# A change to a kernel

A Trainium2 kernel in Tile. Each change is traced through the code before it is run; then its result is given, and at the end why.

## The inputs

From the reference program:

~~~python
kernel_name = 'mk_gnn_resnorm_d1_gnn_r8_2b60a8'
~~~

The reference program's inputs, by name, type and shape:

~~~text
x: float32 [1250, 512]
src: int32 [40000]
dst: int32 [40000]
edge_attr_3: float32 [40000, 3]
edge_weight: float32 [40000]
L0_gnn_W1: float32 [128, 128]
L0_gnn_b1: float32 [128]
L0_gnn_W2: float32 [20, 384]
L0_gnn_b2: float32 [384]
L0_gnn_W3: float32 [128, 384]
L0_gnn_b3: float32 [384]
L0_gnn_U: float32 [128, 128]
L0_gnn_V: float32 [128, 128]
L0_gnn_Wu1: float32 [256, 128]
L0_gnn_bu1: float32 [128]
L0_gnn_Wu2: float32 [128, 384]
L0_gnn_bu2: float32 [384]
~~~

## The kernel

This version passes the check below. Parts that the changes do not touch are left out, as marked.

~~~python
import itertools
import math
from contextlib import ExitStack
import numpy as np
import concourse.bass as bass
import concourse.tile as tile
from concourse import mybir
from concourse._compat import with_exitstack
F32 = mybir.dt.float32
F16 = mybir.dt.float16
BF16 = mybir.dt.bfloat16
F32R = mybir.dt.float32r
# ... lines 13 to 17 left out
P = 128
C = 128
V = 3 * C
R_CUT = 1.4415
N_RBF = 20
# ... lines 23 to 29 left out
CHUNK = 512
# ... lines 31 to 45 left out
def by_component(ap):
    return ap.rearrange("p (k c) -> p k c", k=3)
# ... lines 48 to 71 left out
):
    nc = tc.nc
    n_nodes, width = x.shape
    n_edges = src.shape[0]
    NB = -(-n_nodes // P)
# ... lines 77 to 80 left out
    sh = Shared()
    sh.x, sh.src, sh.dst, sh.edge_attr, sh.edge_weight, sh.out = (
        x, src, dst, edge_attr, edge_weight, out,
    )
    sh.n_nodes, sh.width, sh.n_edges, sh.NB, sh.tail = n_nodes, width, n_edges, NB, tail
    sh.NCH, sh.NGR, sh.NCP = NCH, NGR, NCP
    const = ctx.enter_context(tc.tile_pool(name="const", bufs=1))
    fields = ctx.enter_context(tc.tile_pool(name="fields", bufs=1))
    sh.counts = fields.tile([P, NB, NGR * GSPAN + REACH - GSPAN], F16, name="counts")
    edges = sh.counts.rearrange("s a n -> s (a n)")[:NCP, : 10 * CHUNK].bitcast(F32)
    sh.att_r, sh.src_r, sh.wgt_r = (
        edges[:, a * CHUNK : (a + n) * CHUNK] for a, n in ((0, 3), (3, 1), (4, 1))
    )
# ... lines 94 to 98 left out
    rest = n_edges - full * CHUNK
    unfilled = full // 32 * 32
    def load_edges(t, ap, per=1):
# ... lines 102 to 104 left out
        if rest:
            nc.sync.dma_start(
                t[full : full + 1, : rest * per], flat[n:].rearrange("(o e) -> o e", o=1)
            )
    def numbers(shape, pattern, base, step, name):
        t = const.tile(shape, F32, name=name)
        nc.gpsimd.iota(
            t, pattern=pattern, base=base, channel_multiplier=step,
# ... lines 113 to 130 left out
    sh.nodes = const.tile([P, NB * width], F32, name="nodes")
    sh.xt = sh.nodes.rearrange("p (b f) -> p b f", f=width)
# ... lines 133 to 136 left out
    assert all(0 <= inside - (SHARE * c - MARGIN) < WIN for c in range(full, NCP))
# ... lines 138 to 144 left out
    sh.more = const.tile([P, 3 * size], F32, name="more")
    sh.rooms = [
        t[:, k * size : (k + 1) * size].rearrange("p (t f) -> p t f", t=CPG)
        for t, n in ((sh.more, 3), (sh.nodes, 2)) for k in range(n)
    ]
# ... lines 150 to 154 left out
    of_s = slice(V, width)
    load_inner(nc.scalar, of_s, 1)
    sh.w1_sb = load(nc.sync, w1, [C, C], "w1_sb")
    load_inner(nc.scalar, of_s, 5)
    nc.scalar.activation(warm, warm, AF.Silu)
    for b0 in (1, 5):
        load_inner(nc.gpsimd, slice(0, V), b0)
    load_outer(nc.gpsimd, slice(0, V))
    sh.b1_sb = load(nc.sync, b1.rearrange("(p o) -> p o", o=1), [C, 1], "b1_sb")
    first_last = slice(0, 3, 2)
    three = bias_f.rearrange("(r q) f -> r q f", q=32)[:, 0, :]
    nc.sync.dma_start(three[:, :V], b3.rearrange("(o f) -> o f", o=1).to_broadcast([3, V]))
    sh.w3_sb = load(nc.sync, w3, [C, V], "w3_sb")
# ... lines 168 to 170 left out
    ident = const.tile([P, P], F32)
    nc.vector.tensor_scalar(ident, diff, 0.0, None, op0=ALU.is_equal)
    sh.ones_r = const.tile([BIAS_ROWS, P], BF16, name="ones_r")
# ... lines 174 to 197 left out
    sh.w2_sb = w2_sb
    sh.b3, sh.bu2 = b3, bu2
    nc.gpsimd.tensor_scalar(half_n, half_n, 0.5, None, op0=ALU.mult)
    sh.sel = const.tile([P, 2, P], F32, name="sel")
    for k in range(2):
        nc.gpsimd.tensor_scalar(sh.sel[:, k, :], lane, place[:, k : k + 1], None, op0=ALU.is_equal)
    sh.number = const.tile([P, 2 * P], F16, name="number")
    nc.gpsimd.iota(
        sh.number, pattern=[[1, 2 * P]], base=0, channel_multiplier=0,
        allow_small_or_imprecise_dtypes=True,
    )
    sh.basis = const.tile([P, TPC * CPG, FEAT], F32, name="basis")
    nc.gpsimd.memset(sh.basis[:, :, N_RBF:], 0.0)
    nc.gpsimd.memset(sh.basis[:, :, N_RBF], 1.0)
    sh.node_x = const.tile([P, width], F32, name="node_x")
    nc.gpsimd.memset(sh.node_x, 0.0)
    nc.gpsimd.memset(sh.att_r[unfilled:, :], 0.0)
    sh.shifts = const.tile([P, 16], F32, name="shifts")
    for k, shift in enumerate((MAGIC, -MAGIC, NORM, -0.5 + 0.5 / LOW, -0.5 + 0.5 / P)):
        nc.gpsimd.memset(sh.shifts[:, k : k + 1], shift)
    sh.ones, sh.ident, sh.lane, sh.part, sh.half_n = ones, ident, lane, part, half_n
    sh.carried = fields.tile([P, NGR, TPC * CPG, CARRY], F32, name="carried")
    sh.attr, sh.local = sh.carried[:, :, :, :3], sh.carried[:, :, :, 3]
    sh.weight = fields.tile([P, NGR, TPC * CPG], F32, name="weight")
    sh.src_i = fields.tile([P, NGR, TPC * CPG], I32, name="src_i")
    sh.src_f = fields.tile([P, NGR, TPC * CPG], F32, name="src_f")
    sh.table1 = tc.dram_tile([NB * P, V + 2 * C], F32, name="table1")
    sh.table2 = tc.dram_tile([NB * P, width], F32, name="table2")
    def by_tile(ps, t, col, per, to, bufs):
        turn_tiles(ps.tile([P, TPC, P], F32, name="tp", bufs=bufs), t, col, per, to)
    def turn_tiles(tp, t, col, per, to):
        view = t.rearrange("c (i e k) -> c i e k", i=TPC, k=per)
        for i in range(TPC):
            nc.tensor.transpose(tp[:, i, :NCP], view[:, i, :, col], ident[:NCP, :NCP])
        nc.scalar.copy(
# ... lines 233 to 235 left out
    sh.turn_tiles = turn_tiles
    sh.h_t = const.tile([C, NB * P], F32, name="h_t")
    by_block = sh.h_t.rearrange("c (b p) -> c b p", p=P)
    def turn_s(blocks):
        tp = ps_front.tile([P, 4 * P], F32, name="xs", bufs=2)
        for k, b in enumerate(blocks):
            nc.tensor.transpose(tp[:, k * P : (k + 1) * P], sh.xt[:, b, V:], ident)
        n = len(blocks) * P
        s_t = front.tile([C, 4 * P], F32, name="s_t", bufs=3)
        nc.scalar.copy(s_t[:, :n], tp[:, :n])
        return s_t[:, :n]
    def inner_layer(s_t, blocks):
        step = blocks[1] - blocks[0]
        hp = ps_front.tile([C, 4 * P], F32, name="pp", bufs=4)[:, : len(blocks) * P]
        nc.tensor.matmul(hp, sh.w1_sb, s_t, start=True, stop=True)
        nc.scalar.activation(
            by_block[:, blocks[0] : blocks[-1] + 1 : step, :],
            hp.rearrange("c (b p) -> c b p", p=P), AF.Silu, bias=sh.b1_sb,
        )
    sh.bias = const.tile([BIAS_ROWS, V + 2 * C], BF16, name="bias")
    def part_bias(engine, cols):
# ... lines 257 to 261 left out
        low_row = slice(BIAS_ROWS - 1, BIAS_ROWS)
# ... lines 263 to 276 left out
    assert NB == 10
# ... lines 278 to 280 left out
    part_bias(nc.vector, slice(0, V))
    local_r = front.tile([NCP, CHUNK], F32)
    nc.gpsimd.tensor_scalar(local_r, dst_r, share, None, op0=ALU.subtract)
    nc.gpsimd.tensor_scalar(sh.src_r, sh.src_r.bitcast(I32), float(MARGIN), None, op0=ALU.add)
# ... lines 285 to 321 left out
    part_bias(nc.gpsimd, slice(V, V + 2 * C))
    load_edges(sh.att_r, edge_attr, 3)
    sh.u_sb = load(nc.sync, u, [C, C], "u_sb")
    sh.v_sb = load(nc.sync, v, [C, C], "v_sb")
    sh.wu1_sb = load(nc.sync, wu1.rearrange("(h p) f -> p h f", p=C), [C, 2, C], "wu1_sb")
    sh.bu1_sb = load(nc.sync, bu1.rearrange("(p o) -> p o", o=1), [C, 1], "bu1_sb")
    sh.wu2_sb = load(
        nc.sync, wu2.rearrange("p (h c) -> p h c", c=C)[:, first_last, :], [C, 2, C], "wu2_sb"
    )
# ... lines 331 to 339 left out
def by_sixteen(n):
    whole = n // 16 * 16
    return [(first, end) for first, end in ((0, whole), (whole, n)) if end > first]
def load_nodes(engine, sh, to, first, end, cols, at=0):
    low, high, node = places(sh, first)
    if end > first + 1:
        n = P * (end - first)
        engine.dma_start(
            to[:, first - at : end - at, cols],
# ... lines 349 to 353 left out
def turns(nc, rbf, r, half_n, n):
# ... lines 355 to 363 left out
    whole = rbf.tile([P, n, N_RBF + 1], F32, name="whole")
    nc.vector.tensor_scalar(whole, turn, MAGIC, MAGIC, op0=ALU.add, op1=ALU.subtract)
    nc.vector.tensor_sub(turn, turn, whole)
# ... lines 367 to 383 left out
def second_table(tc, sh):
    nc = tc.nc
    NB, width, x1, ident = sh.NB, sh.width, sh.x1, sh.ident
    with tc.tile_pool(name="upd1", bufs=1) as one, tc.tile_pool(
        name="upd2", bufs=1
    ) as two, tc.tile_pool(name="ps_upd", bufs=1, space=PSUM) as ps_upd:
# ... lines 390 to 395 left out
        for b in range(NB):
            tp = ps_upd.tile([P, 4, P], F32, name="tp", bufs=2)
            for i in range(4):
                nc.tensor.transpose(tp[:, i, :], x1[:, b, i * C : (i + 1) * C], ident)
            x_t = two.tile([P, 3, P], F32)
            nc.vector.tensor_copy(x_t, tp[:, :3, :])
            nc.scalar.copy(s_t[:, b, :], tp[:, 3, :])
# ... lines 403 to 410 left out
            nc.scalar.copy(vu[:, b, :], vu_p.rearrange("p i c -> p (i c)"))
# ... lines 412 to 417 left out
            nc.scalar.copy(vv[:, b, :], vv_flat)
# ... lines 419 to 424 left out
        for b in range(NB):
            np_ = ps_upd.tile([P, P], F32, name="tp", bufs=2)
            nc.tensor.transpose(np_, length[:, b, :], ident)
# ... lines 428 to 432 left out
            h_t = two.tile([C, P], F32)
            nc.scalar.activation(h_t, hp, AF.Silu, bias=sh.bu1_sb)
            sp = ps_upd.tile([P, 2, C], F32)
            nc.tensor.matmul(
                sp.rearrange("p h c -> p (h c)"),
                h_t, sh.wu2_sb.rearrange("p h c -> p (h c)"), start=True, stop=True,
# ... lines 439 to 470 left out
def first_table(tc, sh):
    nc = tc.nc
    NB = sh.NB
    with tc.tile_pool(name="node1", bufs=1) as one, tc.tile_pool(
        name="node2", bufs=2
    ) as two, tc.tile_pool(name="ps_node", bufs=2, space=PSUM) as ps_node:
        s_t = one.tile([C, NB * P], F32)
        h_t = one.tile([C, NB * P], F32)
        for b0 in range(0, NB, 4):
            n = min(4, NB - b0)
            cols = slice(b0 * P, (b0 + n) * P)
            tp = ps_node.tile([P, 4 * P], F32)
            for b in range(n):
                nc.tensor.transpose(tp[:, b * P : (b + 1) * P], sh.xt[:, b0 + b, V:], sh.ident)
# ... lines 485 to 487 left out
            nc.scalar.activation(h_t[:, cols], hp[:, : n * P], AF.Silu, bias=sh.b1_sb)
        for b in range(NB):
            pp = ps_node.tile([P, V], F32)
            nc.tensor.matmul(pp, sh.ones_r, sh.bias[:, :V], start=True, stop=False)
            nc.tensor.matmul(pp, h_t[:, b * P : (b + 1) * P], sh.w3_sb, start=False, stop=True)
            table_row(nc, sh, pp, b, two.tile([P, V + 2 * C], F32, name="row"))
def table_row(nc, sh, pp, b, row):
    nc.scalar.copy(row[:, V:], pp[:, C:])
# ... lines 496 to 501 left out
def windowed(tc, sh):
    nc = tc.nc
    NB, NGR, NCH, width = sh.NB, sh.NGR, sh.NCH, sh.width
    lane, ident = sh.lane, sh.ident
# ... lines 506 to 508 left out
    EPG = TPC * CPG
    CASTS = 2
    FADES = 4
    assert NP == PARTS * LOW and P == 2 * GSPAN and WIN == 2 * SHARE and NGR == 2 * NB
    assert NB * width == 2 * CPG * (V + 2 * C)
    assert LOW == 2 * P and PARTS * REACH <= BANK and sh.n_nodes + MARGIN <= NP
# ... lines 515 to 521 left out
    NT = len(batches)
    def tiles(g, i):
        return [j for j in range(CPG) if lanes(g, i, j)]
    def runs(g, i):
# ... lines 526 to 531 left out
        return [(slice(js[0], js[-1] + 1), len(js), lanes(g, i, js[0])) for js in out]
# ... lines 533 to 542 left out
    ) as pool, tc.manual_schedule(), ExitStack() as banks:
# ... lines 544 to 579 left out
        def split_sources(step):
            if step == 0:
# ... lines 582 to 599 left out
        sums = {1: pool.tile([P, width], F32, name="sums_1", bufs=2)}
        def work():
            return ps_work.tile([P, BANK], F32, name="work")
# ... lines 603 to 626 left out
        def make_turns(g, n, part):
# ... lines 628 to 635 left out
            elif part in (1, 2):
                for k in range(part - 1, min(part, n)):
                    cols = slice(k * N_RBF * EPG, (k + 1) * N_RBF * EPG)
                    at_whole = width + k * N_RBF * EPG
                    whole = sh.h_t[:, at_whole : at_whole + N_RBF * EPG]
                    nc.vector.tensor_scalar(
                        whole, args[:, cols], MAGIC, MAGIC, op0=ALU.add, op1=ALU.subtract
                    )
                    nc.vector.tensor_sub(args[:, cols], args[:, cols], whole)
# ... lines 645 to 648 left out
        def spare_columns(links):
            spare = links[:, PARTS * REACH :]
            assert N_RBF + FADES * EPG <= BANK - PARTS * REACH
            nc.scalar.copy(spare[:, :N_RBF], sh.half_n)
            halves.append(spare[:, :N_RBF])
            return spare[:, N_RBF : N_RBF + FADES * EPG]
        def bring_fades(g):
            n = min(FADES, NGR - g) * EPG
            nc.scalar.copy(fades_at[:, :n], fade[:, g * EPG : g * EPG + n])
            for k in range(0, n, EPG):
                fading[g + k // EPG] = fades_at[:, k : k + EPG]
        def make_basis(g):
            nc.vector.tensor_mul(
                basis[:, :, :N_RBF],
                turn[:, (g + 1) % 2 if g else 0],
                fading.pop(g)[:, :, None].to_broadcast([P, EPG, N_RBF]),
            )
        def turn_basis(g):
            tp = work()
            for i in range(TPC):
                nc.tensor.transpose(
                    tp[:, i * P : (i + 1) * P],
                    basis[:, i * CPG : (i + 1) * CPG, :].rearrange("p t f -> p (t f)"), ident,
                )
            turned[g] = pool.tile([P, TPC, P], F32, name="basis_t", bufs=2)
            nc.scalar.copy(turned[g].rearrange("p i e -> p (i e)"), tp)
# ... lines 675 to 732 left out
        def edge_factors(t):
            g, i = batches[t]
            for j in tiles(g, i):
                rows = slice(j * FEAT, j * FEAT + N_RBF + 1)
# ... lines 737 to 741 left out
        def messages(t):
            g, i = batches[t]
            msg = rows_of.pop(t)
# ... lines 745 to 775 left out
        def add_messages(t):
# ... lines 777 to 779 left out
            agg, msg, js = aggs[g], msgs.pop(t), tiles(g, i)
            for j in js:
                nc.tensor.matmul(
                    agg[j * WIN : (j + 1) * WIN, :], hots[t][:, j, :],
                    msg[:, j, :width], start=(i == 0), stop=False, skip_group_check=True,
                )
            for c in range(3):
                for j in js:
                    nc.tensor.matmul(
                        agg[j * WIN : (j + 1) * WIN, c * C : (c + 1) * C],
                        spread[t][:, j, c, :], msg[:, j, width:],
                        start=False, stop=(i == last_tile(g, j) and c == 2),
                        skip_group_check=True,
                    )
        def count_links(t):
            g, i = batches[t]
            if i == 0:
                adjs[g] = all_links
            adj, one, pair, js = adjs[g], onehots.pop(t), pairs.pop(t), tiles(g, i)
            to = adj[:, : PARTS * REACH].rearrange("s (p n) -> s p n", n=REACH)
            if i == 0 and g:
                nc.tensor.matmul(
                    to[:, :, : REACH - GSPAN], ident, passed.pop(g),
                    start=True, stop=False, skip_group_check=True,
                )
            for j in js:
                m = lanes(g, i, j)
                at = j * SHARE
                nc.tensor.matmul(
                    to[:, :, at : at + WIN], one[:m, j, :],
                    pair[:m, j, :].rearrange("e (p n) -> e p n", n=WIN),
                    start=(i == 0 and j == js[0] and g == 0), stop=(i == last_tile(g, j)),
                    skip_group_check=True,
                )
        def close_group(g):
            agg, rows = aggs.pop(g), group_rows(g)
            if g % 2 == 0:
                assert rows == P
                sums[g] = pool.tile([P, width], F32, name="sums_0", bufs=1)
                nc.scalar.copy(sums[g], agg)
            else:
                own = min(rows, KEPT)
                nc.scalar.copy(sums[g][:own, :], agg[:own, :])
            if g < NGR - 1:
                close_links(g)
            if g % 2 and g + 2 < NGR:
                assert rows == P
                sums[g + 2] = pool.tile([P, width], F32, name="sums_1", bufs=2)
                nc.scalar.copy(sums[g + 2][P - WIN :, :], agg[P - WIN :, :])
        def clear_unused(g):
            rows = group_rows(g)
            if rows < KEPT:
                assert rows == P - WIN
                nc.vector.memset(sums[g][rows:KEPT, :], 0.0)
        def close_links(g):
            adj = links(g)
            if g + 1 < NGR:
                passed[g + 1] = pool.tile([P, PARTS, REACH - GSPAN], F32, name="passed", bufs=1)
                nc.scalar.copy(passed[g + 1], adj[:, :, GSPAN:])
            high = pool.tile([P, PARTS, GSPAN], F32, name="high", bufs=1)
            nc.scalar.activation(
                high, adj[:, :, :GSPAN], AF.Identity, scale=1.0 / PACK, bias=sh.shifts[:, 0:1]
            )
            nc.scalar.activation(kept(g, 1), high, AF.Identity, bias=sh.shifts[:, 1:2])
        def kept(g, h):
            return by_group[:, h, :, g * GSPAN : (g + 1) * GSPAN]
        def low_counts(g):
            nc.vector.scalar_tensor_tensor(
                kept(g, 0), kept(g, 1), -PACK, links(g)[:, :, :GSPAN], op0=ALU.mult, op1=ALU.add
            )
            del adjs[g]
        passed = {}
        def reach(g):
            return tiles(g, 0)[-1] * SHARE + WIN
        def links(g):
            return adjs[g][:, : PARTS * REACH].rearrange("s (p n) -> s p n", n=REACH)[:, :, : reach(g)]
        x1s = {}
        blks = {}
        def sum_block(b, k):
            if k == 0:
                blks[b] = (
# ... lines 861 to 867 stand in the diff
            rows = sh.n_nodes + MARGIN - b * P
            nc.gpsimd.memset(node_x[rows // 32 * 32 :, :], 0.0)
            load_nodes(nc.sync, sh, node_x[:, None, :], b, b + 1, slice(0, width), b)
        QUARTER = P // 4
        def fetch_part(b, k):
            low, high, node = places(sh, b)
            first, end = max(low, k * QUARTER), min(high, (k + 1) * QUARTER)
            at_node = node + first - low
            for i, j in by_sixteen(end - first):
                after_factors(nc.sync.dma_start(
                    node_x[first + i : first + j, :], sh.x[at_node + i : at_node + j, :]
                ))
        def after_factors(got):
            tc.add_manual_dep(
                got.ins, made.ins.name, sync, reason="so that transfers spread over the batches"
            )
        def keep_part(b, k):
            rows = slice(k * QUARTER, (k + 1) * QUARTER)
# ... lines 886 to 903 stand in the diff
        upd = {}
        by_vector = NB - 2, NB - 1
        def turn_nodes(b):
            tp = work() if b < NB - 1 else ps_sum.tile([P, width], F32, name="agg")
            for i in range(4):
                nc.tensor.transpose(
                    tp[:, i * P : (i + 1) * P], x1s[b][:, i * C : (i + 1) * C], ident
                )
            x_t = pool.tile([P, 4, P], F32, name="x_t", bufs=1)
            nc.scalar.copy(x_t.rearrange("p i n -> p (i n)"), tp)
            upd[b] = [x_t]
        def times_u(b):
            x_t = upd[b][0]
            vu_p = work() if b < NB - 1 else ps_sum.tile([P, BANK], F32, name="adj")
            for i in range(3):
                nc.tensor.matmul(
                    vu_p[:, i * C : (i + 1) * C], x_t[:, i, :], sh.u_sb, start=True, stop=True,
                )
            vu = pool.tile([P, V], F32, name="vu", bufs=1)
            nc.scalar.copy(vu, vu_p[:, :V])
            upd[b].insert(1, vu)
        def times_uv(b):
            x_t = upd[b][0]
            vv_p = work() if b < NB - 1 else ps_sum.tile([P, BANK], F32, name="begun")
            for i in range(3):
                nc.tensor.matmul(
                    vv_p[:, i * C : (i + 1) * C], x_t[:, i, :], uv_sb, start=True, stop=True,
                )
            square = pool.tile([P, V], F32, name="square", bufs=1)
            nc.scalar.activation(square, vv_p[:, :V], AF.Square)
            vv = vv_p[:, :V]
            if b < NB - 1:
                vv = pool.tile([P, V], F32, name="vv", bufs=1)
                nc.scalar.copy(vv, vv_p[:, :V])
            upd[b].extend((vv, square))
        def over_parts(out, flat, first):
            parts = flat.rearrange("p (c k) -> p k c", k=3)
            for k in range(3):
                lhs, rhs = (parts[:, k, :], ident) if first else (ident, parts[:, k, :])
                nc.tensor.matmul(out, lhs, rhs, start=(first and k == 0), stop=(k == 2))
        def add_parts(b):
            flat = upd[b].pop()
            total = pool.tile([P, C], F32, name="s1", bufs=1)
            nc.vector.tensor_reduce(
                total, flat.rearrange("p (c k) -> p c k", k=3), AX.X, ALU.add
            )
            upd[b].append(total)
        def lengths(b):
            square = upd[b].pop()
            tp = work()
            if b in by_vector:
                nc.tensor.transpose(tp[:, :P], square, ident)
            else:
                over_parts(tp[:, :P], square, True)
            upd[b].append(tp)
        def ready_root():
            nc.scalar.activation(rooted, quarter, AF.Sqrt)
        def ready_curve():
            nc.scalar.activation(rooted, quarter, AF.Silu)
        def root(b):
            tp = upd[b].pop()
            n_t = pool.tile([C, P], F32, name="n_t", bufs=1)
            nc.scalar.activation(n_t, tp[:, :P], AF.Sqrt)
            upd[b].append(n_t)
        def hidden(b):
            x_t, vu, vv, n_t = upd[b]
            hp = work()
            nc.tensor.matmul(hp[:, :P], sh.wu1_sb[:, 0, :], n_t, start=True, stop=False)
            nc.tensor.matmul(hp[:, :P], sh.wu1_sb[:, 1, :], x_t[:, 3, :], start=False, stop=True)
            upd[b] = [hp, vu, vv]
        def curve(b):
            hp = upd[b][0]
            h_t = pool.tile([C, P], F32, name="h_t", bufs=1)
            nc.scalar.activation(h_t, hp[:, :P], AF.Silu, bias=sh.bu1_sb)
            upd[b] = upd[b][1:] + [h_t]
        def layer(out, h_t, h, stop):
            bias = sh.bias[:, V + h * C : V + (h + 1) * C]
            nc.tensor.matmul(out, sh.ones_r, bias, start=True, stop=False)
            nc.tensor.matmul(out, h_t, sh.wu2_sb[:, h, :], start=False, stop=stop)
        def factors(b):
            vu, vv, h_t = upd[b]
            sp = work()
            if b == NB - 1:
                nc.tensor.matmul(sp[:, : 2 * C], sh.ones_r, sh.bias[:, V:], start=True, stop=False)
                nc.tensor.matmul(
                    sp[:, : 2 * C], h_t, sh.wu2_sb.rearrange("p h c -> p (h c)"),
# ... lines 990 to 993 left out
            layer(sp[:, :C], h_t, 0, True)
# ... lines 995 to 997 left out
        def keep_scale(b):
            sp = upd[b].pop()
            s1 = pool.tile([P, C], F32, name="s1", bufs=1)
            nc.scalar.copy(s1, sp[:, :C])
# ... lines 1002 to 1004 left out
        def layer_of_s(h_t):
            sp = work()
            layer(sp[:, :C], h_t, 1, True)
            return sp
        def scale_row(b):
            vu, vv, h_t, s1 = upd[b]
            row = x1s[b][:, :V]
# ... lines 1012 to 1025 left out
        def dot_row(b):
            vu, vv, h_t, s1 = upd[b]
            if b == NB - 1:
                nc.vector.tensor_mul(vv, vv, s1)
                upd[b] = [h_t, vv]
# ... lines 1031 to 1034 left out
            nc.vector.tensor_mul(prod, x1s[b][:, :V], vv)
            upd[b] = [h_t, prod]
        def end_row(b):
            h_t, prod = upd.pop(b)
            s = x1s[b][:, V:]
            if b == NB - 1:
                for to in upper[:, b, V:], s:
                    nc.vector.tensor_add(to, prod, h_t)
# ... lines 1043 to 1046 left out
                return
            if b == NB - 2:
                nc.vector.tensor_add(s, prod, h_t[:, :C])
                return
            sp = work()
            layer(sp[:, :C], h_t, 1, False)
            over_parts(sp[:, :C], prod, False)
            nc.scalar.copy(x1s[b][:, V:], sp[:, :C])
        def part_row(b, k):
            cols = slice(0, width if b < NB - 1 else V)
            to = upper[:, b, cols]
            if k == 0:
                nc.scalar.copy(to, x1s[b][:, cols])
            else:
                nc.vector.tensor_sub(lower[:, b, cols], x1s[b][:, cols], to.bitcast(F32))
        accs, rest, ended = {}, {}, []
        KEPT_APART = 4
        in_factors = (1, 3, 5, 2)
        out_banks = {}
        def accumulator(b):
            if b in in_factors:
                return out_banks[b][:, 0, :]
            if b == NB - 1:
                return work()
            name = {0: "agg", 7: "agg", 6: "adj", 8: "adj", 4: "begun"}[b]
            return ps_sum.tile([P, width], F32, name=name)
        def five_rows():
            to = next(rooms)
            return to.rearrange("p h f -> p (h f)").rearrange("p (n f) -> p n f", f=width)
        def rows_from(ap, first, n):
            return ap[first * P : (first + n) * P, :].rearrange("(n p) f -> p n f", p=P)
        def load_begun(first):
            to = five_rows()
            nc.sync.dma_start(to, rows_from(spilled, first, 5))
            for k in range(5):
                b = row_order[first + k][0]
                if b < KEPT_APART:
                    partial.setdefault(b, []).append(to[:, k, :])
                else:
                    rest[b] = to[:, k, :]
        def load_rest():
            to = five_rows()
            nc.sync.dma_start(to[:, :KEPT_APART, :], rows_from(resid, 0, KEPT_APART))
            for b in range(KEPT_APART):
                rest[b] = to[:, b, :]
        def add_begun(bs):
            for b in bs:
                for part in partial.pop(b):
                    behind_rows(nc.gpsimd.tensor_add(rest[b], rest[b], part))
        def behind_rows(made):
            if ended:
                tc.add_manual_dep(
                    made.ins, ended[0].ins.name, sync,
                    reason="so that DVE ends the last rows with no other engine at its ports",
                )
        casts = {}
        def cast_counts(copy, name, bufs, size, blocks):
            to = pool.tile([P, size, P], F32R, name=name, bufs=bufs)
            n = 0
            for begin, end, b, wide in blocks:
                m = (end - begin) * wide
                view = counts[:, begin:end, b * P : (b + wide) * P]
                if wide > 1:
                    assert end == begin + 1
                    view = view.rearrange("s a (b n) -> s (a b) n", n=P)
                cast = copy(to[:, n : n + m, :], view)
                behind_rows(cast)
                for k in range(m):
                    casts[(begin, b + k) if wide > 1 else (begin + k, b)] = to[:, n + k, :]
                n += m
        def products(acc, b, first, end, start, stop):
            for a in range(first, end):
                for k, rows in enumerate((upper, lower)):
                    nc.tensor.matmul(
                        acc, casts[a, b], rows[:, a, :],
                        start=(start and a == first and k == 0),
                        stop=(stop and a == end - 1 and k == 1),
                    )
        begun, partial = {}, {}
        def begin_out(chain, a):
# ... lines 1127 to 1151 stand in the diff
                accs[b] = accumulator(b)
            products(accs[b], b, first, end, new, end == NB)
        ending = {}
        def end_out(b, by_vector):
            row = rest.pop(b)
            nc.vector.tensor_add(row, row, accs.pop(b))
            stats = pool.tile([P, 6], F32, name="stats")
            nc.vector.bn_stats(stats, row)
            moments = pool.tile([P, 2], F32, name="moments")
            nc.vector.bn_aggr(moments, stats)
            scale = pool.tile([P, 2], F32, name="scale")
            nc.scalar.activation(scale[:, 0:1], moments[:, 1:2], AF.Sqrt, bias=eps)
            if not by_vector:
                nc.scalar.activation(scale[:, 1:2], moments[:, 0:1], AF.Identity, scale=-1.0)
            ending[b] = row, scale, moments[:, 0:1]
        def norm_out(b, queues=()):
            row, scale, mean = ending.pop(b)
            nc.vector.reciprocal(scale[:, 0:1], scale[:, 0:1])
            if not queues:
                nc.scalar.activation(scale[:, 1:2], scale[:, 1:2], AF.Identity, scale=scale[:, 0:1])
                nc.scalar.activation(
                    row, row, AF.Identity, scale=scale[:, 0:1], bias=scale[:, 1:2]
                )
            ending[b] = row
            n = len(queues)
            for k, queue in enumerate(queues):
                cols = slice(k * width // n, (k + 1) * width // n)
                nc.vector.tensor_scalar(
                    row[:, cols], row[:, cols], mean, scale[:, 0:1],
                    op0=ALU.subtract, op1=ALU.mult,
                )
                store_out(b, queue, cols)
        def store_out(b, queue, cols=slice(0, width)):
            row = ending[b]
            low, high, node = places(sh, b)
            for i, j in by_sixteen(high - low):
                queue.dma_start(
                    sh.out[node + i : node + j, cols], row[low + i : low + j, cols]
                )
        last_step = {}
        for t, (g, _) in enumerate(batches):
            last_step[g] = t
        first, early, late, dve, mid, amid = {}, {}, {}, {}, {}, {}
        def at(when, step, rank, fn, *args):
            when.setdefault(step, []).append((rank, fn, args))
        for g in range(NGR):
            end = last_step[g] + 1
            at(early, end, 0, close_group, g)
            if g == NGR - 1:
                at(dve, end - 4, 9, clear_unused, g)
                at(early, end, 0.3, close_links, g)
            if end + 1 < NT:
                at(amid, end + 1, 1, low_counts, g)
            else:
                at(dve, end, 5, low_counts, g)
        for t in range(NT):
            if t + 1 < NT:
                at(first, t, 9, distances, t + 1)
                at(early, t, 5, mark_sources, t + 1)
        for g in range(1, NGR, 2):
            base, n = 4 * g - 4, min(2, NGR - g)
            if base:
                at(amid, base - 3, 4, make_turns, g, n, 0)
            else:
                at(dve, 0, 4, make_turns, g, n, 0)
            at(dve, max(0, base - 2), 5, make_turns, g, n, 1)
            at(dve, base - 1 if base else 1, 6, make_turns, g, n, 2)
            at(*((early, base + 1, 5.5) if base else (dve, 1, 7)), make_turns, g, n, 3)
            at(amid, base + 2, 5, make_basis, g)
            at(first, base + 3, 1, turn_basis, g)
            if n > 1:
                at(amid, base + 4, 4, make_basis, g + 1)
                at(early, base + 5, 1, turn_basis, g + 1)
        begins, ends = [], {}
        for b in range(NB):
            begin = last_step[2 * b + 1] + 1
            begins.append(begin)
            if b < NB - 1:
# ... lines 1230 to 1237 stand in the diff
                )
                last = (early, 10, 6)
                if b == NB - 2:
                    links_at = (
                        (dve, 1, 1, take_block), (dve, 2, 6, keep_rest), (early, 2, 1, turn_nodes),
                        (early, 3, 1, times_u), (late, 3, 1, times_uv), (late, 4, 1, lengths),
                        (early, 5, 6, root), (early, 6, 1, hidden), (early, 6, 6, curve),
                        (first, 8, 5, factors), (first, 8, 6, keep_scale), (first, 8, 7, scale_row),
                        (first, 8, 8, dot_row), (early, 8, -1, factors_of_s),
                    )
                    last = (early, 8, -0.8)
                elif b == NB - 3:
                    last = (late, 10, 1)
            else:
                at(early, begin, 0.1, sum_block, b, 0)
                at(early, begin, 0.35, sum_block, b, 1)
                links_at = (
                    (dve, 0, 3, take_block), (dve, 2, 4, keep_rest), (early, 1, 6, turn_nodes),
                    (early, 2, 1, times_uv), (late, 2, 1, times_u), (late, 3, 1, lengths),
                    (first, 4, 3, root), (early, 4, 1, hidden), (first, 5, 1, curve),
                    (early, 5, 1, factors), (dve, 6, 1, scale_row),
                    (dve, 6, 1, dot_row),
                )
                last = (first, 7, 1)
            if b in by_vector:
                if b < NB - 1:
                    at(first, begin + 4, 0, add_parts, b)
                    at(early, begin + 8, -0.9, add_parts, b)
                else:
                    at(dve, begin + 2, 3, add_parts, b)
                    at(dve, begin + 2, 3.5, dot_ahead, b)
            if b < NB - 1:
                for k in range(4):
                    at(mid, begin - 5 + k, 1, fetch_part, b, k)
            else:
                at(dve, begin - 3, 9, fetch_nodes, b)
            if b < KEPT_APART:
                for k in range(4):
                    at(mid, begin + 7 + k // 2, 2, keep_part, b, k)
            for when, step, rank, fn in links_at:
                at(when, begin + step, rank, fn, b)
            when, step, rank = last
            if begin + step < NT:
                ends[b] = end = begin + step
                at(when, end, rank, end_row, b)
                parts = (first, end + 1, 2), (dve, end + 1, 6)
            else:
                ends[b] = end = begin + step
                at(when, end, rank, end_row, b)
                parts = ((dve, end - 1, 2),)
            if b == NB - 3:
                parts = parts[0], (dve, NT - 1, 5)
            if b == NB - 2:
                parts = (early, NT, 0.5), (dve, NT, 7)
            for k, (when, step, rank) in enumerate(parts):
                at(when, step, rank, part_row, b, k)
        chains = (
            (0, 0, 4), (4, 0, 4), (5, 0, 5), (2, 0, 5), (3, 0, 4), (1, 0, 6),
            (6, 0, 6), (7, 0, 7), (3, 4, 7), (0, 4, 7),
        )
        row_order = sorted(chains)
        assert len(row_order) == 10
        for b, _, end in sorted(chains):
            begun[b] = end
        units = [(chain, a) for chain in chains for a in range(*chain[1:])]
        slots = (
            (0, early), (0, late), (1, late), (2, early), (2, late), (3, early), (3, late),
            (4, early), (4, late), (5, late), (6, late), (7, early), (7, late), (7, late),
        )
        after = 0
        free_slots = [(8 * c + step, when) for c in range(3, NB) for step, when in slots]
        for chain, a in units:
            ready = max(ends[a] + 2, last_step[2 * chain[0] + 1] + 3, after)
            while free_slots[0][0] < ready:
                free_slots.pop(0)
            step, when = free_slots.pop(0)
            if a == chain[1]:
                block = (a, chain[2], chain[0], 1)
                at(dve, step - 1, 9, cast_counts, nc.scalar.copy, "cast", CASTS, NB - 1, [block])
            at(when, step, 8, begin_out, chain, a)
            after = step
# ... lines 1319 to 1327 stand in the diff
        at(
            dve, NT - 7, 9, cast_counts, nc.scalar.copy, "cast", CASTS, NB - 1,
            [(0, 5, NB - 2, 1)],
        )
        for a, (step, when) in enumerate(
            ((NT - 6, early),) * 3 + ((NT - 5, early), (NT - 4, early))
# ... lines 1334 to 1340 stand in the diff
        for step, first_row in (NT - 2, 0), (NT - 1, 5):
            at(dve, step, 8, load_begun, first_row)
        for when, step, rank, bs in ((dve, NT + 1, 10, (0, 1)), (first, ends[NB - 1], 8, (2, 3))):
            at(when, step, rank, add_begun, bs)
        old = NB - 1
        units = [
            (2, 5), (5, 5), (1, 6), (2, 6), (5, 6), (1, 7), (2, 7), (3, 7), (5, 7),
            (0, 7), (1, 8), (2, 8), (0, 8), (3, 8), (5, 8),
        ]
        ahead_of_last = (0, 1, 2, 3, 5)
        assert sorted(units) == [(b, a) for b in ahead_of_last for a in range(begun[b], old)]
        spare = (
            (early, 0, 1), (late, 0, 2), (early, 1, 2), (late, 2, 1), (late, 3, 1),
            (late, 4, 2), (early, 5, 2), (late, 5, 4),
        )
        left = iter(units)
        for when, step, n in spare:
            for b, a in itertools.islice(left, n):
                at(when, NT + step, 7, add_out, b, a, a + 1)
        assert next(left, None) is None
        copy = nc.gpsimd.tensor_copy
        at(
            dve, NT + 1, 9, cast_counts, copy, "cast_last", 1, NB + 2,
            [(old, NB, 0, NB), (begun[7], old, 7, 1)],
        )
        for when, step, rank, bs in (
            (dve, NT - 2, 9, (1, 2, 0)), (dve, NT - 2, 9, (3, 5)), (first, ends[NB - 1], 0, (6, 4)),
            (first, ends[NB - 1], 9, (old,)), (first, ends[NB - 1], 11, (old - 1,)),
        ):
            blocks = [(begun.get(b, 0), old, b, 1) for b in bs]
            by = nc.scalar.copy if bs == (6, 4) else copy
            at(when, step, rank, cast_counts, by, "cast", CASTS, NB - 1, blocks)
        def run(when, step):
            for _, fn, args in sorted(when.get(step, []), key=lambda task: task[0]):
                fn(*args)
        att_r = sh.att_r
        def turn_u():
            tp = work()
            nc.tensor.transpose(tp[:, :C], sh.u_sb, ident)
            ut = pool.tile([C, P], F32, name="n_t", bufs=1)
            nc.scalar.copy(ut, tp[:, :C])
            upd["ut"] = ut
        def make_uv():
            tp = work()
            nc.tensor.matmul(tp[:, :C], upd.pop("ut"), sh.v_sb, start=True, stop=True)
            nc.scalar.copy(uv_sb, tp[:, :C])
        at(late, 1, 1, turn_u)
        at(late, 2, 1, make_uv)
        def turn_attr(k, tp):
            sh.turn_tiles(tp, att_r, k, 3, sh.attr[:, :, :, k])
        uv_sb = pool.tile([C, C], F32, name="uv", bufs=1)
        ratios()
        cosines()
        for k in range(4):
            make_turns(0, 1, k)
        split_sources(0)
        fades(0)
        fades(1)
        make_basis(0)
        nc.gpsimd.memset(sums[1][P - WIN :, :], 0.0)
        split_sources(1)
        ps_work = banks.enter_context(tc.tile_pool(name="ps_work", bufs=1, space=PSUM))
        ps_sum = banks.enter_context(tc.tile_pool(name="ps_sum", bufs=1, space=PSUM))
        [eb] = new_banks("eb", [CPG])
        made_in.update({t: eb for t in range(NT - 3)})
        all_links = ps_sum.tile([P, BANK], F32, name="adj")
        fades_at = spare_columns(all_links)
        turn_basis(0)
        for k in range(3):
            to = (
                ps_sum.tile([P, BANK], F32, name=("agg", "begun")[k]) if k < 2 else work()
            )
            turn_attr(k, to.rearrange("p (i e) -> p i e", i=TPC))
        bring_fades(1)
        for g in range(1 + FADES, NGR, FADES):
            at(early, 4 * g - 3, 6, bring_fades, g)
        distances(0)
        mark_sources(0)
        ahead = 3
        for t in range(ahead - 1):
# ... lines 1421 to 1423 left out
        behind = set(amid) - {last + 1 for last in last_step.values()}
        for t in range(max(*first, *early, *late, *dve, *mid) + 1):
            if t < NT:
                messages(t)
            if t == NT - 4:
                assert all(len(tiles(*batches[u])) == CPG // 2 for u in range(NT - 3, NT))
# ... lines 1430 to 1438 left out
            run(early, t)
# ... lines 1440 to 1448 left out
            run(late, t)
            run(dve, t)
        soon_out = 0, 1, 2
        for k, rows in enumerate((upper, lower)):
            for b in soon_out:
                nc.tensor.matmul(
                    accs[b], casts[old, b], rows[:, old, :], start=False, stop=(k == 1)
# ... lines 1456 to 1471 left out
def _general(ctx, tc, sh):
    nc = tc.nc
    n_edges, width, NB = sh.n_edges, sh.width, sh.NB
    lane, ident = sh.lane, sh.ident
# ... lines 1476 to 1484 left out
    NT = NG * GROUP
    edges = ctx.enter_context(tc.tile_pool(name="edges", bufs=1))
    sh.bu2_sb = edges.tile([P, 2, C], F32, name="bu2_sb")
    for h, first in ((0, 0), (1, 2 * C)):
        part_of = bass.AP(tensor=sh.bu2.tensor, offset=sh.bu2.offset + first, ap=[[0, P], [1, C]])
        nc.sync.dma_start(sh.bu2_sb[:, h, :], part_of)
    x1 = sh.x1 = sh.xt
# ... lines 1492 to 1505 left out
    assert EJ <= sh.NGR * TPC * CPG
    weight_e = sh.weight.rearrange("p g t -> p (g t)")[:EP, :EJ]
    nc.sync.dma_start(weight_e, sh.edge_weight.rearrange("(p j) -> p j", p=EP))
    before = edges.tile([P, P], F32)
    diff = sort_pool.tile([P, P], I32)
    nc.gpsimd.iota(diff, pattern=[[1, P]], base=0, channel_multiplier=-1)
    nc.vector.tensor_scalar(before, diff, 0.0, None, op0=ALU.is_gt)
# ... lines 1513 to 1519 left out
    zeros = sh.node_x
# ... lines 1521 to 1523 left out
    slots = edges.tile([P, NT, REC], F32)
# ... lines 1525 to 1538 left out
    assert EJ <= width
# ... lines 1540 to 1549 left out
    end = edges.tile([P, NB], F32)
    first = sort_pool.tile([EP, NB], F32)
    with tc.tile_pool(name="ps_sort", bufs=1, space=PSUM) as ps_sort:
# ... lines 1553 to 1563 left out
        nc.vector.tensor_tensor_scan(end, ones[:, :NB], groups, 0.0, op0=ALU.mult, op1=ALU.add)
        nc.vector.tensor_sub(start, end, groups)
# ... lines 1566 to 1574 left out
    slot = sort_pool.tile([EP, EJ], F32)
# ... lines 1576 to 1583 left out
    nc.vector.scalar_tensor_tensor(row_i, lane_i, float(NT), tile_i, op0=ALU.mult, op1=ALU.add)
# ... lines 1585 to 1602 left out
    nc.vector.tensor_scalar(last_f, end, -1.0, float(P), op0=ALU.add, op1=ALU.mult)
    last_i = edges.tile([P, NB], I32)
    nc.vector.tensor_scalar(last_i, last_f, sh.part, None, op0=ALU.add)
# ... lines 1606 to 1617 left out
    with tc.tile_pool(name="rbf", bufs=2) as rbf:
        for q in range(NQ):
            ts = slice(q * TQ, (q + 1) * TQ)
            wave = waves(nc, rbf, turns(nc, rbf, slots[:, ts, 3], sh.half_n, TQ), TQ)
            damp(nc, rbf, slots[:, ts, 3], wave, basis[:, ts, :], TQ)
    def edge_sums(table, sums, begin, finish, add, pool, ps_agg):
# ... lines 1624 to 1626 left out
        def close_group(g):
            total_g = pool.tile([P, width], F32, name="total_g", bufs=4)
            nc.vector.scalar_tensor_tensor(
                total_g, running[0], keep[:, g : g + 1], aggs.pop(g), op0=ALU.mult, op1=ALU.add
            )
            nc.sync.dma_start(sums[g * P : (g + 1) * P, :], total_g)
            running[0] = total_g
        for step in range(NT + LAG):
            t = step
            if t < NT:
# ... lines 1637 to 1643 left out
                begin(t, rows_t)
                hots[t] = pool.tile([P, P], F32, name="hot", bufs=4)
                nc.vector.tensor_scalar(hots[t], lane, slots[:, t, 4:5], None, op0=ALU.is_equal)
            t = step - LAG
            if t >= 0:
# ... lines 1649 to 1651 left out
                nc.tensor.matmul(
                    aggs[g], hots.pop(t), finish(t), start=(i == 0), stop=(i == GROUP - 1)
# ... lines 1654 to 1657 left out
        for b in range(NB):
            block = pool.tile([P, width], F32, name="block", bufs=4)
            nc.gpsimd.indirect_dma_start(
                out=block,
                out_offset=None,
                in_=sums,
# ... lines 1664 to 1670 left out
    ) as ps_bt, tc.manual_schedule():
        basis_t, ebs, msgs = {}, {}, {}
        def turn_basis(g):
            tp = ps_bt.tile([P, P], F32, name="tp")
            nc.tensor.transpose(
                tp, basis[:, g * GROUP : (g + 1) * GROUP, :].rearrange("p t f -> p (t f)"), ident
            )
            basis_t[g] = pool.tile([P, P], F32, name="basis_t")
            nc.scalar.copy(basis_t[g], tp)
        def edge_factors(t):
# ... lines 1681 to 1684 left out
            rows = slice(i * FEAT, i * FEAT + N_RBF + 1)
# ... lines 1686 to 1688 left out
        def begin1(t, rows_t):
            if t + LEAD < NT:
                edge_factors(t + LEAD)
            eb = ebs.pop(t)
# ... lines 1693 to 1700 left out
            nc.vector.tensor_mul(
                by_component(msg[:, :V]),
                by_component(rows_t[:, :V]),
# ... lines 1704 to 1706 left out
        def finish1(t):
            msg, along = msgs.pop(t)
            nc.vector.tensor_add(msg[:, :V], msg[:, :V], along)
            return msg[:, : V + C]
        def add1(b, block):
            nc.vector.tensor_add(
                x1[:, b, :V].rearrange("p (c k) -> p k c", k=3),
                xt[:, b, :V].rearrange("p (c k) -> p k c", k=3),
                by_component(block[:, :V]),
            )
            nc.vector.tensor_add(x1[:, b, V:], xt[:, b, V:], block[:, V:])
# ... lines 1718 to 1724 left out
    ) as ps_agg:
        nc.vector.tensor_add(xt, xt, x1)
        def add2(b, block):
            nc.vector.tensor_add(x1[:, b, :], xt[:, b, :], block)
            n = P if b < NB - 1 else sh.tail
            y = pool.tile([P, width], F32, name="y")
            normalize(tc, sh, pool, x1[:, b, :], y, 0, n, b * P)
        rows_of = {}
        with tc.manual_schedule():
            edge_sums(sh.table2, sums2, rows_of.__setitem__, rows_of.pop, add2, pool, ps_agg)
# ... lines 1735 to 1763 left out
~~~

## The check

Each version is built for the chip and then run in the instruction-level simulator with its race detector on. The run must end, and the outputs must be finite and agree with the reference within bounds. A version can fail by a data race, a semaphore race, a deadlock, NaN or inf, wrong values, a read of memory that it has not written, or a refusal by the build. The simulator fills memory that was never written with NaN and refuses most reads of bytes that still belong to an earlier tile. Tile gives a tile its slot at its first write; tiles of one tag take their slots in the order in which the code first writes them, while other ready work may be reordered; a deadlock over slots is found when the kernel is built. The race detector takes semaphore waits and drains, with what follows from them, as order. Queue order serves between TensorE's matmuls and transposes, except in the row-tile case below; on another engine it does not order a compute instruction's write after an earlier compute instruction's read, whatever the distance. It also counts as data races, when nothing orders them, two engines on one PSUM bank and 32-partition quadrant, reads included; two matmuls from different row tiles of one tiling mode into one bank and quadrant; and two Pool instructions in which different Q7 cores both read or both write the same 16 partitions, the cores being counted from each operand's start partition. A wait on an engine's compute instruction covers its earlier compute instructions. Most reads of SBUF or PSUM bytes last written under another tensor's name are refused, padding included.

## Change 1, to the kernel above

~~~diff
--- before.py
+++ after.py
@@ -861,7 +861,8 @@
                     work() if b < NB - 1 else ps_sum.tile([P, BANK], F32, name="begun")
                 )
             nc.tensor.matmul(
-                blks[b], sh.sel[:, k, :], sums.pop(2 * b + k), start=(k == 0), stop=(k == 1)
+                blks[b], sh.sel[:, k, :], sums.pop(2 * b + k), start=(k == 0),
+                stop=(k == 1 and b >= NB - 2),
             )
         node_x = sh.node_x
         def fetch_nodes(b):
@@ -886,18 +887,39 @@
             after_factors(nc.sync.dma_start(
                 resid[b * P + rows.start : b * P + rows.stop, :], sh.h_t[rows, :width]
             ))
+        def add_nodes(b, stop):
+            parts = slice(0, V), slice(V, width)
+            nc.tensor.matmul(
+                by_component(blks[b][:, parts[0]]), ident,
+                node_x[:, parts[0]].rearrange("p (c k) -> p k c", k=3),
+                start=False, stop=stop, skip_group_check=True,
+            )
+            nc.tensor.matmul(
+                blks[b][:, parts[1]], ident, node_x[:, parts[1]],
+                start=False, stop=stop, skip_group_check=True,
+            )
+        def copy_rows(to, blk):
+            nc.scalar.copy(
+                to[:, :V].rearrange("p (c k) -> p k c", k=3), by_component(blk[:, :V])
+            )
+            nc.scalar.copy(to[:, V:], blk[:, V:])
         def take_block(b):
+            x1 = x1s[b] = pool.tile([P, width], F32, name="x1", bufs=3)
+            if b < NB - 2:
+                copy_rows(x1, blks[b])
+                return
             blk, xb = blks.pop(b), node_x
-            x1 = pool.tile([P, width], F32, name="x1", bufs=3)
             nc.vector.tensor_add(
                 x1[:, :V].rearrange("p (c k) -> p k c", k=3),
                 xb[:, :V].rearrange("p (c k) -> p k c", k=3),
                 by_component(blk[:, :V]),
             )
             nc.vector.tensor_add(x1[:, V:], xb[:, V:], blk[:, V:])
-            x1s[b] = x1
         def keep_rest(b):
             both = sh.h_t[:, :width]
+            if b < NB - 2:
+                copy_rows(both, blks.pop(b))
+                return
             nc.vector.tensor_add(both, x1s[b], node_x)
             if b == NB - 1:
                 rest[b] = both
@@ -1127,25 +1149,24 @@
             b, begin, end = chain
             if a == begin:
                 accs[b] = ps_sum.tile([P, BANK], F32, name="begun")
-            products(accs[b], b, a, a + 1, a == begin, a == end - 1)
+            whole = a == end - 1 and b >= KEPT_APART
+            products(accs[b], b, a, a + 1, a == begin, a == end - 1 and not whole)
             if a == end - 1 and b < NB - 2:
                 copy_begun(b, chain)
         def copy_begun(b, chain=None):
+            if b >= KEPT_APART:
+                nc.tensor.matmul(
+                    accs[b], ident, sh.h_t[:, :width], start=False, stop=True
+                )
             to = pool.tile([P, width], F32, name="begun", bufs=1)
             nc.scalar.copy(to, accs.pop(b))
-            if b < KEPT_APART:
+            if b < NB - 2:
                 store_begun(chain, to)
             else:
                 rest[b] = to
         def store_begun(chain, to):
             n = row_order.index(chain)
             nc.sync.dma_start(spilled[n * P : (n + 1) * P, :], to)
-        def join_rest(chain):
-            to = rest.pop(chain[0])
-            nc.vector.tensor_add(to, to, sh.h_t[:, :width])
-            store_begun(chain, to)
-        def join_kept(b):
-            nc.gpsimd.tensor_add(rest[b], rest[b], sh.h_t[:, :width])
         def add_out(b, first, end):
             new = b not in accs
             if new:
@@ -1230,8 +1251,11 @@
                 assert begin == 8 * b + 8
                 at(late, begin, 1, sum_block, b, 0)
                 at(first, begin + 1, 1, sum_block, b, 1)
+                if b < NB - 2:
+                    at(first, begin + 1, 1.1, add_nodes, b, True)
+                    at(early, begin + 2, 1, add_nodes, b, True)
                 links_at = (
-                    (dve, 1, 1, take_block), (dve, 2, 6, keep_rest), (early, 3, 6, turn_nodes),
+                    (late, 1, 1, take_block), (late, 2, 1, keep_rest), (early, 3, 6, turn_nodes),
                     (early, 4, 1, times_u), (late, 4, 1, times_uv), (late, 5, 1, lengths),
                     (first, 6, 3, root), (late, 6, 1, hidden), (first, 7, 1, curve),
                     (late, 7, 1, factors), (dve, 8, 1, scale_row), (dve, 9, 3, dot_row),
@@ -1319,9 +1343,7 @@
             if a == chain[2] - 1:
                 after = step + 1
                 if chain[0] >= KEPT_APART:
-                    join = after + (after % 8 == 1)
-                    assert 4 <= join - last_step[2 * chain[0] + 1] <= 11
-                    at(dve, join, 1, join_rest, chain)
+                    assert 4 <= step - last_step[2 * chain[0] + 1] <= 10
         last_chain = (NB - 2, 0, 5)
         begun[NB - 2] = 5
         assert after < NT - 5
@@ -1334,7 +1356,6 @@
         ):
             at(when, step, 9, begin_out, last_chain, a)
         at(early, NT - 2, 7, copy_begun, NB - 2)
-        at(dve, NT - 2, 10, join_kept, NB - 2)
         at(early, NT, 0.6, ready_root)
         at(early, NT - 3, 7, ready_curve)
         at(dve, NT - 4, 2, load_rest)
~~~

### Trace

**Step 1. The hunks in order.**
- `sum_block`: the second selection matmul into `blks[b]` loses its stop flag for b < NB-2.
- `add_nodes` (new): two TensorE matmuls of `ident` with `node_x` into the bank of `blks[b]`.
- `copy_rows` (new): two ScalarE copies from PSUM to SBUF.
- `take_block`: for b < NB-2 it copies the bank into the `x1` tile and no longer pops `blks`.
- `keep_rest`: for b < NB-2 it copies the bank into `sh.h_t[:, :width]` and pops `blks`.
- `begin_out`, `copy_begun`: for b >= KEPT_APART the remainder in `sh.h_t` is added by a matmul into the tag `begun`; `join_rest` and `join_kept` are removed.
- Schedule: `add_nodes` twice, at `first` begin+1 and `early` begin+2; `take_block` and `keep_rest` move from `dve` to `late`, at begin+1 and begin+2.
- The chain loop drops the join task and asserts a window; the `join_kept` call goes.

**Step 2. Arithmetic of the block sum.** Does adding the nodes twice spoil x1? With b = 0, begin = 8. `late` 8 runs `sum_block(0, 0)` with start; `first` 9, rank 1, runs k = 1, and rank 1.1 runs `add_nodes`. The bank then holds sums + x. `late` 9 copies that into x1. `early` 10 adds x again, giving x1 + x, and `late` 10 copies it to `h_t`. The old code computed `both = x1 + node_x`, the same value. The second call has start=False, so on columns whose written-bits are set it adds, as the Trainium skill's PSUM page states; the stop flag has no hardware effect there. Values agree.

**Step 3. Shapes and operands.** `blks[b][:, 0:384]` viewed as [128, 3, 128] is contiguous; `node_x[:, 0:384]` viewed as `p (c k) -> p k c` is [128, 3, 128] with steps 1 and 3. Counts match, and 384 + 128 = 512 fp32 stays in one bank. The output is PSUM, the inputs are SBUF fp32, and ScalarE may read PSUM. Could 0 × NaN leak through `ident`? `nc.gpsimd.memset(sh.node_x, 0.0)` writes all 128 rows before any fetch, so rows outside `places` are finite. That closes the operand question.

**Step 4. Reuse of `node_x`.** Fetches for block b+1 begin at `mid` begin_{b+1} - 5 = begin_b + 3. The last reader of block b is `add_nodes` at `early` begin_b + 2, earlier in code order, and Tile tracks the write after read. For b = 7 the next block is 8, fetched at mid 67 and later; `add_nodes(7)` is at 66. No overlap.

**Step 5. `copy_begun` with `h_t`.** For b = 4, begin = 40, `keep_rest` writes `h_t` at `late` 42, where `last_step[9]` = 39. The chain's last `begin_out` must lie 4 to 10 steps after 39, that is 43 to 49, by the new assert. The next writer of `h_t[:, :width]` here is `keep_rest(5)` at `late` 50. The read therefore sees block 4. `rest` is no longer needed for b in 4..7 there; `load_begun` refills `rest[b]` from `spilled`. For b = 8, `keep_rest` takes the old vector path at `dve` 74, and `copy_begun(8)` reads at `early` NT - 2. With four batches per group and 20 groups, NT is near 80 (the exact list is left out), so that is near 78, before block 9 overwrites `h_t`. Values close.

**Step 6. Lifetime of the PSUM slot behind `blks[b]`.** `blks[b]` for b < NB-1 comes from `work()`, which is `ps_work.tile([P, BANK], F32, name="work")`; the pool is `tc.tile_pool(name="ps_work", bufs=1, space=PSUM)`. No bufs override appears, so tag `work` has exactly one slot. Before, the slot was freed by `take_block` at `dve` begin+1. Now its last reader is `keep_rest` at `late` begin+2. Is any other `work` tile first written in code order between `late` begin and `late` begin+2?

Users by step modulo 8, with begin ≡ 0:
- `turn_basis`: `first` base+3 and `early` base+5, so 3 and 5. Clear.
- `turn_nodes` early 3, `times_u` early 4, `times_uv` late 4, `lengths` late 5, `hidden` late 6, `factors` late 7. Clear.
- `end_row`: `last = (early, 10, 6)`, so begin_b + 10 = begin_{b+1} + 2, in `early`, rank 6. This falls inside the window.

**Step 7. Following that collision at the first trip.** `end_row(0)` is at `early` 18, rank 6. For b = 0 neither early return applies, so it runs `sp = work()`, `layer(sp[:, :C], h_t, 1, False)`, `over_parts`, then `nc.scalar.copy(x1s[b][:, V:], sp[:, :C])`. Block 1 has begin = 16:
- `late` 16: `sum_block(1, 0)` takes the slot.
- `first` 17: `sum_block(1, 1)`, `add_nodes(1)`.
- `late` 17: `take_block(1)` copies.
- `early` 18, rank 1: `add_nodes(1)` again.
- `early` 18, rank 6: `end_row(0)` wants to write a new `work` tile first.
- `late` 18: `keep_rest(1)` is the last reader of `blks[1]`.

The loop prints `run(early, t)` before `run(late, t)`, so `end_row(0)` precedes `keep_rest(1)`. The slot is released only after all accessors of `blks[1]`, `keep_rest(1)`'s two ScalarE copies included. TensorE's first matmul in `end_row(0)` therefore waits for those copies. On ScalarE, `end_row(0)`'s own copy stands ahead of them under `tc.manual_schedule()`, and it waits for the same TensorE matmuls. ScalarE is strict FIFO, as the Trainium skill's PSUM page says of its queue. The cycle is closed.

**Step 8. Can something break the cycle?** A second slot would, but bufs=1 is printed and the `work` tile passes no bufs. A different step for `end_row` would, but only b = NB-2 and b = NB-3 override `last`; b = 0..6 keep `(early, 10, 6)`. A middle trip, b = 3: `end_row(3)` at early 42, `keep_rest(4)` at late 42, the same. For b = 6: early 66 against `keep_rest(7)` at late 66, the same. For b = 7, `last = (late, 10, 1)` is step 74, where block 8 uses the old path with `take_block` at `dve` 73; no collision there. The guard `begin + step < NT` only alters `parts`.

**Step 9. Weighing.** Values, operands and the `node_x` and `h_t` lifetimes hold on the printed lines. The lengthened life of the single `work` slot meets `end_row` of the previous block seven times, the first at step 18, on every schedule. The forecast is a slot deadlock, found when the kernel is built, before any simulated value matters. The left-out lines show no other source of slots.

Verdict before the run: it deadlocks (chance of passing: 6 in 100).

### Result

The version deadlocked.

~~~text
DeadlockException: Deadlock detected!
Tile work_1629 (needed by I-1630, InstMatmult from kernel.py::1003) is waiting for a slot of tag 'work' (without tag= or offset=, a tile's tag is its name) of pool 'ps_work' (bufs=1); all of that tag's slots are held by work_1524.
If the tiles on a line above must be live at the same time, raise bufs= for their tag or give some of them another tag.
  line 1781, in kernel: with tile.TileContext(nc) as tc:
~~~

## Trying a fix

Step 7 found it: `work_1629`, wanted by matmult I-1630 in `layer`, fits the tile of `end_row`; `work_1524` fits `blks` of the next block, held in `ps_work` (bufs=1) until `late` `keep_rest`. That last read must precede `early` rank 6; moving it leaves `end_row` alone.

~~~diff
--- before.py
+++ after.py
@@ -1256,5 +1256,5 @@
                     at(early, begin + 2, 1, add_nodes, b, True)
                 links_at = (
-                    (late, 1, 1, take_block), (late, 2, 1, keep_rest), (early, 3, 6, turn_nodes),
+                    (late, 1, 1, take_block), (early, 2, 2, keep_rest), (early, 3, 6, turn_nodes),
                     (early, 4, 1, times_u), (late, 4, 1, times_uv), (late, 5, 1, lengths),
                     (first, 6, 3, root), (late, 6, 1, hidden), (first, 7, 1, curve),
~~~

At `early` begin+2 the order becomes `add_nodes` rank 1, `keep_rest` rank 2, `end_row` rank 6, so the slot's last reader stands ahead of its next writer in all seven trips. The write of `sh.h_t` moves earlier within its step; by the assert the previous chain reads it at begin+1 of this block at the latest. The main risks are a left-out `work` user and a race or group check that the deadlock hid. Chance of passing: 80 in 100.

The patched version stopped with an error in the simulator.

~~~text
RuntimeError: Attempt to read from psum tensor work_1000 but that data is in the middle of an accumulation group. 
~~~

### A second try, on top of the first

The first fault is gone: the build ends, and a fault that it hid now shows. The simulator refuses a read of `work_1000`, its accumulation group being open; the message names no line. The tile is likely `blks[0]`. For b < NB-2, `sum_block` opens a group over all 512 columns with a checked start, and the change's `stop=(k == 1 and b >= NB - 2)` never ends it. Only the two partial matmuls of `add_nodes` carry a stop, and their `skip_group_check=True` likely leaves the checked group open when `take_block` reads. The repair here closes that group with a checked matmul. Stopping at k = 1 does so over its whole region, with no check removed; `add_nodes` still accumulates with `start=False`. `copy_begun` needs nothing: its checked, full-width matmul ends the group.

~~~diff
--- before.py
+++ after.py
@@ -863,5 +863,5 @@
             nc.tensor.matmul(
                 blks[b], sh.sel[:, k, :], sums.pop(2 * b + k), start=(k == 0),
-                stop=(k == 1 and b >= NB - 2),
+                stop=(k == 1),
             )
         node_x = sh.node_x
~~~

The checked group then ends at k = 1, before any read. Adding after a stop under `skip_group_check=True`, which both `add_nodes` calls carry too, already passes in `count_links`, whose windows of width WIN = 2 * SHARE overlap while earlier ones have stopped, so both `add_nodes` calls should be accepted; a stop leaves the written-bits set, so they add. The message names no reader, so another group could be meant, and a race or a value error may still be hidden. Chance of passing: 83 in 100.

The patched version passed the check.

The run confirms both cures together, the patched version not having been run on a chip. Moving `keep_rest` cures the slot deadlock. Restoring the stop mends the group's marking for the simulator; on hardware that flag has no effect. Given up are the withheld stop and the room up to `late` begin+2. The first try's choice of tiles and the second's open group in `work_1000` stay likely; overlapping windows in `count_links` rest partly on left-out `last_tile`.

## Why change 1 failed

A tag with one slot admits the next tile only after the last reader of the current one, and tiles of a tag are first written in code order; the check's text states the order. Before the change, `take_block` at `dve` begin+1 was that last reader. The simulator also refuses a read inside an open accumulation group; `stop=(k == 1)` had closed it before any read.

On a chip. The build stops while the instructions are being ordered, so no program exists and nothing reaches a chip.

The trace in hindsight. Steps 6 and 7 decided the build's failure: the lifetime of the single `work` slot set against `end_row` at begin+10. The recount agrees: `end_row(0)` is at 18, `end_row(3)` at 42, `end_row(6)` at 66, seven collisions for blocks 0 to 6.

Step 2 holds on values and on the hardware effect of the stop flag, but no step asks what the simulator makes of a group whose checked matmuls never stop. The first try's run met that second fault.

Step 8 is false in "only b = NB-2 and b = NB-3 override `last`": block NB-1 also sets `last = (first, 7, 1)`. Blocks 0 to 6 are unaffected. Step 6's list of `work` users leaves out `turn_u` and `make_uv` (`late` 1 and 2), which are over before the first window opens at step 8. Step 9's "The left-out lines show no other source of slots" is unsupported, since those lines are not printed.

Step 5's NT near 80 rests on the left-out list of batches, and step 7 takes the place of `first` within a step from left-out lines. The deciding order, `run(early, t)` before `run(late, t)`, is printed.

The patched version keeps both `add_nodes` calls and passed, so its run bears out the values that steps 2 to 5 argued for, within the check's bounds.

To carry over. When a change lets a later task read a tile of a one-slot tag, list every other first write of that tag between the old last reader and the new one, tasks of the neighbouring block included, and check whether the new reader stands behind them in code order. When it moves a stop flag, check that the group is closed for the simulator before each read.
